# A change to a kernel

A Trainium2 kernel in Tile. Each change is traced through the code before it is run; then its result is given, and at the end why.

## The inputs

The reference program's inputs, by name, type and shape:

~~~text
x: float32 [6250, 256]
src: int32 [100000]
dst: int32 [100000]
edge_weight: float32 [100000]
L0_gnn_W0: float32 [256, 256]
L0_gnn_b0: float32 [256]
L0_gnn_g0: float32 [256]
L0_gnn_beta0: float32 [256]
L0_gnn_W1: float32 [256, 256]
L0_gnn_b1: float32 [256]
L0_gnn_g1: float32 [256]
L0_gnn_beta1: float32 [256]
L0_ffn_Wr: float32 [256, 8]
L0_ffn_br: float32 [8]
L0_ffn_ln_g: float32 [8, 256]
L0_ffn_ln_b: float32 [8, 256]
L0_ffn_W1: float32 [8, 256, 1024]
L0_ffn_b1: float32 [8, 1024]
L0_ffn_W2: float32 [8, 1024, 256]
L0_ffn_b2: float32 [8, 256]
L1_gnn_W_self: float32 [256, 256]
L1_gnn_b_self: float32 [256]
L1_gnn_W_msg: float32 [256, 256]
L1_gnn_b_msg: float32 [256]
L1_gnn_ln_gamma: float32 [256]
L1_gnn_ln_beta: float32 [256]
L1_ffn_attention_mask: float32 [8, 1, 1, 512]
L1_ffn_wr: float32 [256, 1]
L1_ffn_br: float32 [1]
L1_ffn_w1: float32 [256, 1024]
L1_ffn_b1: float32 [1024]
L1_ffn_w2: float32 [1024, 256]
L1_ffn_b2: float32 [256]
~~~

## The kernel

This version passes the check below. Parts that the changes do not touch are left out, as marked.

~~~python
from contextlib import ExitStack
import concourse.bass as bass
import concourse.tile as tile
from concourse import mybir
F32 = mybir.dt.float32
F16 = mybir.dt.float16
I32 = mybir.dt.int32
AF = mybir.ActivationFunctionType
OP = mybir.AluOpType
AX = mybir.AxisListType
PSUM = bass.MemoryType.PSUM
N = 6250
D = 256
E = 100000
P = 128
NB = 49
NPAD = NB * P
SB = 256
NI = 25
R = 18
NR = (E + R - 1) // R
JG = 7
NJG = NB // JG
IC = NI * R
SX = 16.0
SW = 64.0
EPS = 1e-5
FAR = 16384
NE = 8
HID = 1024
TB = 256
REG = NPAD + TB
NBLK = 56
ROW = 2 * D + 8
NPERM = NE * REG + TB
WC1 = 2 * 2 * HID + 16
WCOL = WC1 + 8 * 2 * D + D
C2 = (E + P - 1) // P
KK = N // 2 - 1
SMB = 11
LEAD = 7
# ... lines 42 to 47 stand in the diff
def bc_rows(ap, n):
    return bass.AP(tensor=ap.tensor, offset=ap.offset, ap=[[0, n], [1, ap.shape[1]]])
class K:
    def __init__(self, ctx, tc, A):
        self.ctx, self.tc, self.nc, self.A = ctx, tc, tc.nc, A
    def pool(self, name, bufs=1, psum=False):
        if psum:
            return self.tc.tile_pool(name=name, bufs=bufs, space=PSUM)
        return self.tc.tile_pool(name=name, bufs=bufs)
    def consts(self):
        nc = self.nc
        cp = self.cp = self.ctx.enter_context(self.pool("cp"))
        wk = self.ctx.enter_context(self.pool("cwk"))
        def iota(name, shape, pattern, base, cm, dt):
            f = cp.tile(shape, F32, name=name + "f")
            nc.gpsimd.iota(f, pattern=pattern, base=base, channel_multiplier=cm,
                           allow_small_or_imprecise_dtypes=True)
            if dt == F32:
                return f
            h = cp.tile(shape, F16, name=name)
            nc.vector.tensor_copy(h, f)
            return h
        self.pidx = iota("pidx", [P, 1], [[0, 1]], 0, 1, F32)
        jp = iota("jp", [P, P], [[1, P]], 0, -1, F32)
        self.jblk = iota("jblk", [P, NB], [[1, NB]], 0, 0, F32)
        self.iotaB = iota("iotaB", [P, NBLK], [[1, NBLK]], 0, 0, F32)
        self.iotaS = iota("iotaS", [P, SB], [[1, SB]], 0, 0, F16)
        self.identf = cp.tile([P, P], F32, name="identf")
        nc.vector.tensor_scalar(self.identf, jp, 0.0, None, op0=OP.is_equal)
        self.ident = cp.tile([P, P], F16, name="ident")
        nc.vector.tensor_scalar(self.ident, jp, 0.0, None, op0=OP.is_equal)
        self.stri = cp.tile([P, P], F16, name="stri")
        nc.vector.tensor_scalar(self.stri, jp, 0.0, None, op0=OP.is_gt)
        self.ltf = cp.tile([P, P], F32, name="ltf")
        nc.vector.tensor_scalar(self.ltf, jp, 0.0, None, op0=OP.is_lt)
        self.ones = cp.tile([P, P], F16, name="ones")
        nc.vector.memset(self.ones, 1.0)
        self.mhalf = cp.tile([P, 16], F32, name="mhalf")
        nc.vector.memset(self.mhalf, -0.5)
    def rsqrt(self, out, var, n, eps, scale=1.0):
        nc = self.nc
        t = self.wk.tile([P, n], F32, name=f"rs{n}")
        s2 = 1.0 / (scale * scale)
        nc.vector.tensor_scalar(t, var, s2, eps * s2, op0=OP.mult, op1=OP.add)
        nc.gpsimd.tensor_tensor(out, t, self.mhalf[:, :n], op=OP.pow)
    def norm0(self):
        nc, tc = self.nc, self.tc
        self.X0F = tc.dram_tile([NPAD, D], F32, name="X0F")
        self.wk = self.wk0
        G = JG
        for g in range(NB // G):
            xb = self.wk.tile([P, G, D], F32, name="xb", bufs=2)
            nc.sync.dma_start(xb, self.A["x"][g * G * P:(g + 1) * G * P, :].rearrange("(c p) f -> p c f", p=P))
            st = self.wk.tile([P, G, 6], F32, name="st0")
            mv = self.wk.tile([P, G, 2], F32, name="mv0")
            for c in range(G):
                nc.vector.bn_stats(st[:, c, :], xb[:, c, :])
                nc.vector.bn_aggr(mv[:, c, :], st[:, c, :])
            rs = self.wk.tile([P, G], F32, name="rs0")
            self.rsqrt(rs, mv[:, :, 1], G, EPS, SX)
            nm = self.wk.tile([P, G], F32, name="nm0")
            nc.vector.scalar_tensor_tensor(nm, mv[:, :, 0], -1.0, rs, op0=OP.mult, op1=OP.mult)
            xf = self.wk.tile([P, G, D], F32, name="xf", bufs=2)
            for c in range(G):
                nc.scalar.activation(xf[:, c, :], xb[:, c, :], AF.Identity, bias=nm[:, c:c + 1], scale=rs[:, c:c + 1])
            hs = self.x0hl[:, g * G:(g + 1) * G, :]
            nc.vector.tensor_copy(hs[:, :, 0:D], xf)
            nc.vector.tensor_sub(hs[:, :, D:2 * D], xf, hs[:, :, 0:D])
            nc.sync.dma_start(self.X0F[g * G * P:(g + 1) * G * P, :].rearrange("(c p) f -> p c f", p=P), xf)
        nc.vector.memset(self.x0hl[:, :, 2 * D:2 * D + 1], 1.0)
    def windows(self, pool, ps):
        nc, A = self.nc, self.A
        NH = A["heads"].shape[1]
        hi = pool.tile([P, NH], I32, name="hi")
        nc.sync.dma_start(hi, A["heads"])
        hf = pool.tile([P, NH], F32, name="hf")
        nc.vector.tensor_copy(hf, hi)
        edge = pool.tile([P, NB], F32, name="edge")
        nc.vector.tensor_scalar(edge, self.jblk, float(P), None, op0=OP.mult)
        cm = pool.tile([P, NB, NH], F32, name="cm")
        nc.vector.tensor_tensor(cm, bc(hf[:, None, :], [P, NB, NH]), bc(edge[:, :, None], [P, NB, NH]), op=OP.is_lt)
# ... lines 129 to 142 left out
    def bucket_consts(self, pool):
        nc = self.nc
        def iota(name, shape, pattern, base):
            f = pool.tile(shape, F32, name=name + "f", tag="iof")
            nc.gpsimd.iota(f, pattern=pattern, base=base, channel_multiplier=0, allow_small_or_imprecise_dtypes=True)
# ... lines 148 to 152 left out
    def buckets(self, pool, ps, g):
        nc = self.nc
        js = slice(g * JG, (g + 1) * JG)
# ... lines 156 to 160 left out
        sl = pool.tile([P, JG, R], F16, name="sl")
        nc.vector.scalar_tensor_tensor(sl, ti, -256.0, src, op0=OP.mult, op1=OP.add)
# ... lines 163 to 166 left out
        nc.vector.tensor_tensor(v, tj, bc(self.jblk[:, js, None], [P, JG, R]), op=OP.is_equal)
# ... lines 168 to 170 left out
        full = [P, JG, NI, R]
        nc.vector.tensor_tensor(B, bc(sb[:, :, None, :], full), bc(self.iotaI[:, None], full), op=OP.is_equal)
        BS = pool.tile([P, JG, 2 * NI, R], F16, name="BS")
        nc.vector.tensor_tensor(BS[:, :, 0:NI], B, bc(sl[:, :, None, :], full), op=OP.mult)
        nc.vector.tensor_tensor(BS[:, :, NI:2 * NI], B, bc(dl[:, :, None, :], full), op=OP.mult)
        po = ps.tile([P, JG, 2 * NI], F32, name="po")
        for t in range(JG):
# ... lines 178 to 188 left out
            nc.vector.tensor_tensor(oh, bc(rk[:, None, :], [P, P, R]), self.iotaL, op=OP.is_equal)
# ... lines 190 to 205 left out
    def split(self, out_hi, out_lo, src, scale, tmp):
        nc = self.nc
        nc.vector.tensor_scalar(out_hi, src, scale, None, op0=OP.mult)
        nc.vector.scalar_tensor_tensor(out_lo, src, scale, out_hi, op0=OP.mult, op1=OP.subtract)
# ... lines 210 to 240 left out
    def mp_pools(self, ctx, b=False):
# ... lines 242 to 244 left out
        self.px = ctx.enter_context(self.pool("px", 1, True))
        self.wa = ctx.enter_context(self.pool("wa", 3))
        self.wp = ctx.enter_context(self.pool("wp", 2))
    def p4_pools(self, ctx):
        self.pa = ctx.enter_context(self.pool("pa", 2, True))
        self.p4 = ctx.enter_context(self.pool("p4", 1, True))
        self.px = ctx.enter_context(self.pool("px4", 1, True))
        self.pf = ctx.enter_context(self.pool("pf", 2, True))
        self.py = ctx.enter_context(self.pool("py", 1, True))
        self.wr = ctx.enter_context(self.pool("wr", 1))
        self.w4 = ctx.enter_context(self.pool("w4", 1))
    def build(self, i, g):
        nc = self.nc
        js = slice(g * JG, (g + 1) * JG)
        d = self.wa.tile([P, P, JG], F16, name="dm")
        nc.vector.tensor_tensor(d, bc(self.slD[:, i, None, js], [P, P, JG]), self.iotaD, op=OP.is_equal)
        at = self.wa.tile([P, JG, SB], F16, name="at")
        for t in range(JG):
            if t % 2 == 0:
                p = self.pt.tile([P, 2, SB], F32, name="pa")
            s = self.wa.tile([P, SB], F16, name="sm", bufs=SMB)
            nc.vector.tensor_scalar(s, self.iotaS, self.slS[:, i, g * JG + t:g * JG + t + 1], None, op0=OP.is_equal)
            nc.tensor.matmul(p[:, t % 2, :], d[:, :, t], s, start=True, stop=True)
            if t % 2 or t == JG - 1:
                nc.scalar.copy(at[:, t - t % 2:t + 1, :], p[:, 0:t % 2 + 1, :])
            if t == JG - 1:
                nc.sync.dma_start(self.AT[i, :, js, :], at)
            yield at
    def apply(self, i, j, at, xhl, extra, acc):
        nc = self.nc
        for h in range(2):
            w = at[:, j % JG, h * P:(h + 1) * P]
# ... lines 277 to 287 left out
    def tr(self, uh):
        nc = self.nc
        pT = self.px.tile([P, 2, 2, P], F16, name="pT")
# ... lines 291 to 298 left out
    def linear(self, uT, W, brow):
        nc = self.nc
        ph = self.px.tile([P, D], F32, name="ph")
        nc.tensor.matmul(ph, self.ones, brow, start=True, stop=False)
        for k in range(2):
            for a, b in ((0, 0), (0, 1), (1, 0)):
                nc.tensor.matmul(ph, uT[:, a, k, :], W[:, k, b, :], start=False, stop=(k == 1 and a == 1))
        return ph
    def stats(self, ph, eps):
# ... lines 308 to 310 left out
        nc.vector.bn_stats(st, ph)
# ... lines 312 to 315 left out
    def spread(self, todo, n, gen, slots):
        for k in slots:
            todo.setdefault(n + k, []).append(gen)
    def run_todo(self, todo, n=None):
        for m in (sorted(todo) if n is None else [n]):
            for f in todo.pop(m, []):
                next(f, None)
    SLOTS_A = (-12, 9, 11, 13, 15, 17, 26, 28, 30, 32, 35)
    SLOTS_B = (-12, 1, 2, 6, 7, 11, 13, 14, 16, 17, 20, 21, 23, 24, 27, 30, 31, 33, 36, 38, 40, 43, 45)
    def layer_a(self):
        ats = {}
        def builds():
            for i in range(NI):
                for g in range(NJG):
                    for at in self.build(i, g):
                        ats[i, g] = at
                        yield
        b = builds()
        for _ in range(LEAD):
            next(b, None)
        prep = self.prep_experts()
        todo = {}
        for n in range(NI * NB):
            i, j = divmod(n, NB)
            if j == 0:
                acc = [self.pu.tile([P, D + 2], F32, name=f"acc{h}") for h in range(2)]
                for h in range(2):
                    if 2 * i + h < NB:
                        self.spread(todo, n + NB + 15 * h, self.post_a(2 * i + h, acc[h]), self.SLOTS_A)
            next(b, None)
            self.apply(i, j, ats[i, j // JG], self.x0hl, 1, acc)
            self.run_todo(todo, n)
            if n > 2 * NB and n % 8 == 0:
                next(prep, None)
        self.run_todo(todo)
        for _ in prep:
            pass
    def layer_b(self):
        nc = self.nc
        ats = {}
        def load(m):
            if m < NI * NJG:
                i, g = divmod(m, NJG)
                at = self.wa.tile([P, JG, SB], F16, name="at2", bufs=5)
                nc.sync.dma_start(at, self.AT[i, :, g * JG:(g + 1) * JG, :])
                ats[i, g] = at
        for m in range(4):
            load(m)
        todo = {}
        for n in range(NI * NB):
            i, j = divmod(n, NB)
            if j == 0:
                acc = [self.pu.tile([P, D + 2], F32, name=f"acc{h}") for h in range(2)]
                for h in range(2):
                    if 2 * i + h < NB:
                        self.spread(todo, n + NB + 24 * h, self.post_b(2 * i + h, acc[h]), self.SLOTS_B)
# ... lines 372 to 374 left out
            self.run_todo(todo, n)
        self.run_todo(todo)
    def post_a(self, blk, acc):
# ... lines 378 to 394 left out
        ph = self.linear(uT, self.W0, self.b0)
        yield
        t, mv = self.stats(ph, EPS * (SX * SW) ** 2)
        yield
        rs = wp.tile([P, 1], F32, name="rs")
        nc.gpsimd.tensor_tensor(rs, t, self.mhalf[:, :1], op=OP.pow)
        yield
        hn = wp.tile([P, D], F32, name="hn")
        nc.vector.tensor_scalar(hn, ph, mv[:, 0:1], rs, op0=OP.subtract, op1=OP.mult)
        yield
        nc.gpsimd.tensor_mul(hn, hn, self.g0)
        nc.gpsimd.tensor_add(hn, hn, self.be0)
        yield
        hh = wp.tile([P, D], F32, name="h")
        nc.scalar.activation(hh, hn, AF.Silu)
        nc.scalar.activation(self.x1hl[:, blk, 0:D], hh, AF.Copy, scale=SX)
        hs = wp.tile([P, D], F32, name="hs")
        nc.scalar.activation(hs, hh, AF.Copy, scale=SX)
        nc.gpsimd.tensor_sub(self.x1hl[:, blk, D:2 * D], hs, self.x1hl[:, blk, 0:D])
        nc.sync.dma_start(self.H1F[blk * P:(blk + 1) * P, :], hs)
    def post_b(self, blk, acc):
        nc, wp = self.nc, self.wp
        rows = slice(blk * P, (blk + 1) * P)
# ... lines 418 to 431 left out
        ph = self.linear(uT, self.W1, self.b1)
        yield
        t, mv = self.stats(ph, EPS * (SX * SW) ** 2)
        yield
        rs = wp.tile([P, 1], F32, name="rs")
        nc.gpsimd.tensor_tensor(rs, t, self.mhalf[:, :1], op=OP.pow)
        yield
        hn = wp.tile([P, D], F32, name="hn")
        nc.vector.tensor_scalar(hn, ph, mv[:, 0:1], rs, op0=OP.subtract, op1=OP.mult)
        yield
        nc.gpsimd.tensor_mul(hn, hn, self.g1)
        nc.gpsimd.tensor_add(hn, hn, self.be1)
        yield
        hh = wp.tile([P, D], F32, name="h")
        nc.scalar.activation(hh, hn, AF.Silu)
# ... lines 447 to 453 left out
        rs = wp.tile([P, 1], F32, name="rs")
        nc.gpsimd.tensor_tensor(rs, t, self.mhalf[:, :1], op=OP.pow)
        yield
        nm = wp.tile([P, 1], F32, name="nm")
        nc.vector.scalar_tensor_tensor(nm, mv[:, 0:1], -1.0, rs, op0=OP.mult, op1=OP.mult)
        xt = wp.tile([P, D], F32, name="xt")
        nc.scalar.activation(xt, x1, AF.Identity, bias=nm, scale=rs)
        yield
        t, mv = self.stats(xt, EPS)
        rs = wp.tile([P, 1], F32, name="rs")
        nc.gpsimd.tensor_tensor(rs, t, self.mhalf[:, :1], op=OP.pow)
        yield
        pX = self.px.tile([P, 2, P], F32, name="pX")
# ... lines 467 to 472 left out
        nc.vector.tensor_scalar(rs2, rs, SX, None, op0=OP.mult)
# ... lines 474 to 478 left out
        pr = self.px.tile([P, 24], F32, name="pr")
# ... lines 480 to 482 left out
        rf = wp.tile([P, ROW // 2], F32, name="row", bufs=3)
# ... lines 484 to 495 left out
        nc.vector.tensor_tensor(oh, bc(e2[:, :, None], [P, 2, 8]), bc(self.jblk[:, None, 0:8], [P, 2, 8]), op=OP.is_equal)
# ... lines 497 to 509 left out
        nc.vector.tensor_tensor(oh, oh, bc(t8[:, None, :], [P, 2, 8]), op=OP.mult)
        pf = wp.tile([P, 2], F32, name="pf")
        nc.vector.tensor_reduce(pf, oh, op=OP.add, axis=AX.X)
        pi = wp.tile([P, 2], I32, name="pi", bufs=3)
# ... lines 514 to 519 left out
        for k in range(2):
# ... lines 521 to 523 left out
            self.scat.append(st)
        yield
    def expert_bias(self, pool, ps):
        nc, A = self.nc, self.A
        lb = pool.tile([P, NE, 2], F32, name="elb", bufs=1)
        nc.sync.dma_start(lb, A["elb"])
        b1 = pool.tile([P, NE, 8], F32, name="eb1", bufs=1)
        nc.sync.dma_start(b1, A["eb1"])
        bo = pool.tile([P, NE, 8], F32, name="ebo", bufs=1)
# ... lines 533 to 535 left out
        for e in range(NE):
            f = pool.tile([P, 2, HID], F32, name="ebw", bufs=2)
            nc.sync.dma_start(f, A["ew1"][e].rearrange("(k p) h -> p k h", p=P))
            pb = ps.tile([P, 8], F32, name="pb", bufs=1)
# ... lines 540 to 546 left out
    def prep_experts(self):
# ... lines 548 to 553 left out
        for e in range(NE):
            for k in range(2):
# ... lines 556 to 560 left out
                nc.vector.scalar_tensor_tensor(h[:, 1], f, gs[:, e, k:k + 1], h[:, 0], op0=OP.mult, op1=OP.subtract)
# ... lines 562 to 572 left out
    def block_map(self, pool, ps):
# ... lines 574 to 592 left out
        full = [P, NBLK, 8]
        ge = pool.tile(full, F32, name="ge")
        nc.vector.tensor_tensor(ge, bc(self.iotaB[:, :, None], full), bc(cu[:, None, :], full), op=OP.is_ge)
        eb = pool.tile([P, NBLK], F32, name="eb")
        nc.vector.tensor_reduce(eb, ge, op=OP.add, axis=AX.X)
        nc.vector.tensor_tensor(ge, ge, bc(nb[:, None, :], full), op=OP.mult)
# ... lines 599 to 616 left out
    def experts(self):
        nc, tc = self.nc, self.tc
        W, XR, XT, HH, IDX, WT = {}, {}, {}, {}, {}, {}
        def load(b):
# ... lines 621 to 624 left out
            XR[b] = self.wx.tile([P, 2, ROW // 2], F32, name="xrw", bufs=4)
            nc.sync.dma_start(XR[b], self.PERM[bass.ds(r, TB), :].rearrange("(m p) c -> p m c", p=P))
            for n, (o, m) in enumerate(((0, WC1), (WC1, WCOL))):
                w = self.wx.tile([P, (m - o) // 2], F32, name=f"wt{n}", bufs=3)
                W[b, n] = w.bitcast(F16)
                nc.sync.dma_start(w, self.WPK[bass.ds(e, 1), :, o // 2:m // 2].rearrange("e p c -> p (e c)"))
        def turn(b):
# ... lines 632 to 641 left out
            XT[b] = self.wx.tile([P, 2, 2, TB], F16, name="xT", bufs=2)
# ... lines 643 to 649 left out
            WT[b] = self.wx.tile([P, 2], F32, name="wtok", bufs=3)
# ... lines 651 to 655 left out
            IDX[b] = self.wx.tile([P, 2], I32, name="ti", bufs=3)
            nc.vector.tensor_scalar(IDX[b], z, -1.0, None, op0=OP.add)
        def hidden(b):
            w = W[b, 0]
            bias = w[:, 4 * HID:WC1].bitcast(F32)
            HH[b] = self.wx.tile([P, 2, 8, TB], F16, name="hh", bufs=2)
            for c in range(0, 8, 2):
                ph = self.ph.tile([P, 2, TB], F32, name="ph")
                hf = self.wx.tile([P, 2, TB], F32, name="hf", bufs=3)
                for d in range(2):
                    n = 0
                    for k in range(2):
                        for a, q in ((0, 0), (0, 1), (1, 0)):
                            o = (k * 2 + q) * HID + (c + d) * P
                            nc.tensor.matmul(ph[:, d, :], w[:, o:o + P], XT[b][:, a, k, :], start=(n == 0), stop=(n == 5))
                            n += 1
                for d in range(2):
                    nc.scalar.activation(hf[:, d, :], ph[:, d, :], AF.Gelu, bias=bias[:, c + d:c + d + 1],
                                         scale=1.0 / (SX * SW))
                nc.vector.tensor_copy(HH[b][:, 0, c:c + 2, :], hf)
                nc.vector.tensor_sub(HH[b][:, 1, c:c + 2, :], hf, HH[b][:, 0, c:c + 2, :])
        def out(b):
            w, hh = W[b, 1], HH[b]
            for m in range(2):
                py = self.py.tile([P, D], F32, name="py")
# ... lines 681 to 686 left out
                y = self.wx.tile([P, D], F32, name="yo", bufs=4)
# ... lines 688 to 695 left out
        for b in range(NBLK + 1):
            if b < NBLK:
# ... lines 698 to 700 left out
                next(prep, None)
            if b:
                out(b - 1)
        for _ in prep:
            pass
    def prep4(self):
# ... lines 707 to 720 left out
        self.gam, self.bet = self.vec(b4, "gam"), self.vec(b4, "bet")
        self.wrv, self.brv = self.vec(b4, "wrv"), self.vec(b4, "brv")
# ... lines 723 to 725 left out
        self.b_sm = self.row2(b4, tw, ["bself", "bmsg"], SX * SW)
# ... lines 727 to 732 left out
        nc.vector.tensor_scalar(self.Wm, f, SW / SU, None, op0=OP.mult)
        self.Ws = b4.tile([P, 2, 2, D], F16, name="Ws")
        self.F1 = b4.tile([P, 2, 2, HID], F16, name="F1")
        self.F2 = b4.tile([P, 8, 2, D], F16, name="F2")
        for src, dst, k, c in [("wst", self.Ws, 2, 2)] + [("fw1", self.F1, 2, 1)] + [("fw2", self.F2, 8, 4)]:
            w = A[src].rearrange("(k p) n -> p k n", p=P)
            for o in range(0, k, c):
                f = tw.tile([P, c, w.shape[2]], F32, name=f"f{src}")
                nc.sync.dma_start(f, w[:, o:o + c, :])
                yield
                self.split(dst[:, o:o + c, 0], dst[:, o:o + c, 1], f, SW, None)
                yield
        f = tw.tile([P, P, OT], F32, name="iof")
        nc.gpsimd.iota(f, pattern=[[1, P], [0, OT]], base=0, channel_multiplier=0, allow_small_or_imprecise_dtypes=True)
        self.iotaO = b4.tile([P, P, OT], F16, name="iotaO")
        nc.vector.tensor_copy(self.iotaO, f)
        self.ws = b4.tile([P, NB], F32, name="ws")
        self.mask = b4.tile([P, NB], F32, name="mask")
    def norm2(self):
        nc = self.nc
        self.wk = self.w2
        for g in range(NB // JG):
            rows = slice(g * JG * P, (g + 1) * JG * P)
            xb = self.w2.tile([P, JG, D], F32, name="xb2", bufs=3)
            nc.sync.dma_start(xb, self.X1F[rows, :].rearrange("(c p) f -> p c f", p=P))
            st = self.w2.tile([P, JG, 6], F32, name="st2")
            mv = self.w2.tile([P, JG, 2], F32, name="mv2")
            for c in range(JG):
                nc.vector.bn_stats(st[:, c, :], xb[:, c, :])
                nc.vector.bn_aggr(mv[:, c, :], st[:, c, :])
            rs = self.w2.tile([P, JG], F32, name="rs2")
            self.rsqrt(rs, mv[:, :, 1], JG, EPS, SX)
            nm = self.w2.tile([P, JG], F32, name="nm2")
            nc.vector.scalar_tensor_tensor(nm, mv[:, :, 0], -1.0, rs, op0=OP.mult, op1=OP.mult)
            xf = self.w2.tile([P, JG, D], F32, name="xf2", bufs=2)
            for c in range(JG):
                nc.scalar.activation(xf[:, c, :], xb[:, c, :], AF.Identity, bias=nm[:, c:c + 1], scale=rs[:, c:c + 1])
            nc.scalar.dma_start(self.XN2[rows, :].rearrange("(c p) f -> p c f", p=P), xf)
    @staticmethod
    def chunk_range(j):
        import math
        per = E * P / N
        def slack(m):
            t = min(max(m * P / N, 0.0), 1.0)
            return 4.2 * math.sqrt(E * t * (1 - t)) + 32
        lo = max(0, math.floor((per * j - slack(j)) / P))
        hi = min(C2, math.ceil((per * (j + 1) + slack(j + 1)) / P))
        return lo, hi
    def flag2(self, pool, ps):
        nc = self.nc
        rng = [self.chunk_range(j) for j in range(NB)]
        lo = pool.tile([P, C2], F32, name="clo")
        hi = pool.tile([P, C2], F32, name="chi")
        runs = []
        for c in range(C2):
            js = [j for j in range(NB) if rng[j][0] <= c < rng[j][1]]
            v = (js[0] * P, (js[-1] + 1) * P)
            assert js == list(range(js[0], js[-1] + 1))
            if runs and runs[-1][2] == v:
                runs[-1][1] = c + 1
            else:
                runs.append([c, c + 1, v])
        for a, b, v in runs:
            nc.gpsimd.memset(lo[:, a:b], float(v[0]))
            nc.gpsimd.memset(hi[:, a:b], float(v[1]))
        pad = pool.tile([P, C2], F32, name="cpad")
        nc.vector.tensor_scalar(pad, self.dstf, float(FAR), None, op0=OP.is_equal)
        nc.vector.tensor_tensor(lo, self.dstf, lo, op=OP.is_ge)
        nc.vector.tensor_tensor(hi, self.dstf, hi, op=OP.is_lt)
        nc.vector.tensor_mul(lo, lo, hi)
        nc.vector.tensor_add(lo, lo, pad)
        c = pool.tile([P, 1], F32, name="fc2")
        nc.vector.tensor_reduce(c, lo, op=OP.add, axis=AX.X)
        ch = pool.tile([P, 1], F16, name="fh2")
        nc.vector.tensor_copy(ch, c)
        pf = ps.tile([P, 1], F32, name="pc")
        nc.tensor.matmul(pf, self.ones, ch, start=True, stop=True)
        self.fl2 = self.cp.tile([P, 1], I32, name="fl2")
        nc.vector.tensor_scalar(self.fl2, pf, float(C2 * P), None, op0=OP.is_equal)
    def rsq(self, out, v, n):
# ... lines 813 to 830 stand in the diff
            blocks += [(G, q) for q in range(n)]
        if agg is not None:
            for j, (G, q) in enumerate(blocks):
                if q == 0:
                    gen = self.group(G)
                    next(gen)
                u = self.w4.tile([P, D], F32, name="u4", bufs=2)
                nc.sync.dma_start(u, agg[j * P:(j + 1) * P, 0:D])
                nc.vector.tensor_scalar(u, u, SU, None, op0=OP.mult)
                for _ in self.post2(G, q, u):
                    pass
                if q == G["n"] - 1:
                    for _ in gen:
                        pass
            return
        rng = [self.chunk_range(j) for j in range(NB)]
        raw, ring, todo = {}, {}, {}
        nxt = [0, 0]
        def gathers(upto):
            while nxt[0] < min(upto, C2):
                c = nxt[0]
                raw[c] = self.wr.tile([P, D], F32, name="raw", bufs=RAW)
                nc.gpsimd.indirect_dma_start(out=raw[c], out_offset=None, in_=self.XN2,
                                             in_offset=bass.IndirectOffsetOnAxis(ap=self.srci[:, c:c + 1], axis=0))
                nxt[0] += 1
        def weighted(upto):
            while nxt[1] < min(upto, C2):
                c = nxt[1]
                gathers(c + RAW)
                t, w, f = self.wr.tile([P, 2, D], F16, name="rows", bufs=RING), self.w8[:, c:c + 1], raw.pop(c)
                nc.scalar.activation(t[:, 0, :], f, AF.Copy, scale=w)
                nc.vector.scalar_tensor_tensor(t[:, 1, :], f, w, t[:, 0, :], op0=OP.mult, op1=OP.subtract)
                ring[c] = t
                nxt[1] += 1
        hot = {}
        def onehots():
            for j in range(NB):
                lo, hi = rng[j]
                dr = self.w4.tile([P, 32], F16, name="dr", bufs=3)
# ... lines 870 to 884 stand in the diff
                gen = self.group(G)
                next(gen)
            lo, hi = rng[j]
# ... lines 888 to 921 stand in the diff
        u = agg
        if len(agg.shape) == 3:
            t = w4.tile([P, D], F32, name="t4")
# ... lines 925 to 931 stand in the diff
        for k in range(2):
            for a in range(2):
# ... lines 934 to 945 stand in the diff
            for a, b in ((0, 0), (0, 1), (1, 0)):
# ... lines 947 to 956 stand in the diff
        G["ph"] = self.p4.tile([P, 4, D], F32, name="ph4")
        G["st"] = w4.tile([P, 4, 6], F32, name="st4")
# ... lines 959 to 1026 stand in the diff
            pf = self.pf.tile([P, 4 * P], F32, name="pf4")
            m = 0
            for k in range(2):
                for a, b in ((0, 0), (0, 1), (1, 0)):
# ... lines 1031 to 1042 stand in the diff
            for c in range(8):
# ... lines 1044 to 1055 stand in the diff
        last = self.ws[:, NB - 1:NB]
        v = pool.tile([P, 1], F32, name="sv")
        nc.vector.tensor_scalar(v, self.pidx, float(N - (NB - 1) * P), None, op0=OP.is_lt)
        nb = pool.tile([P, 1], F32, name="snb")
        nc.vector.tensor_scalar(nb, v, -big, big, op0=OP.mult, op1=OP.add)
        nc.vector.tensor_mul(last, last, v)
        nc.vector.tensor_add(last, last, nb)
        key = pool.tile([P, 1], I32, name="skey")
        nc.vector.memset(key, 0)
        i16 = pool.tile([P, 15], I32, name="si16")
        nc.gpsimd.iota(i16, pattern=[[1, 15]], base=1, channel_multiplier=0)
        full = [P, 15, NB]
        def to_float(bits, key, n):
            s = pool.tile([P, n], I32, name=f"sb{n}")
            nc.vector.tensor_scalar(s, key, 31, -1, op0=OP.arith_shift_right, op1=OP.bitwise_xor)
            nc.vector.tensor_scalar(s, s, -2 ** 31, None, op0=OP.bitwise_or)
            nc.vector.tensor_tensor(bits, s, key, op=OP.bitwise_xor)
        for r in range(8):
            sh = 28 - 4 * r
            cand = pool.tile([P, 15], I32, name="scand")
            nc.vector.tensor_scalar(cand, i16, sh, None, op0=OP.logical_shift_left)
            nc.vector.tensor_tensor(cand, cand, bc(key, [P, 15]), op=OP.bitwise_or)
            th = pool.tile([P, 15], I32, name="sth")
            to_float(th, cand, 15)
            cm = pool.tile(full, F16, name="scm")
            nc.vector.tensor_tensor(cm, bc(self.ws[:, None, :], full), bc(th.bitcast(F32)[:, :, None], full), op=OP.is_ge)
            ct = pool.tile([P, 15], F16, name="sct")
            with nc.allow_low_precision(reason="counts up to 49 are exact"):
                nc.vector.tensor_reduce(ct, cm, op=OP.add, axis=AX.X)
            pc = ps.tile([P, 64], F32, name="pc")
            nc.tensor.matmul(pc[:, 0:15], self.ones, ct, start=True, stop=True)
            ok = pool.tile([P, 15], F32, name="sok")
            nc.vector.tensor_scalar(ok, pc[:, 0:15], float(KK), None, op0=OP.is_ge)
            m = pool.tile([P, 1], F32, name="sm")
            nc.vector.tensor_reduce(m, ok, op=OP.add, axis=AX.X)
            mi = pool.tile([P, 1], I32, name="smi")
            nc.vector.tensor_copy(mi, m)
            nc.vector.tensor_scalar(mi, mi, sh, None, op0=OP.logical_shift_left)
            nc.vector.tensor_tensor(key, key, mi, op=OP.bitwise_or)
        tb = pool.tile([P, 1], I32, name="stb")
        to_float(tb, key, 1)
        t = tb.bitcast(F32)
        gt = pool.tile([P, NB], F32, name="sgt")
        nc.vector.tensor_scalar(gt, self.ws, t, None, op0=OP.is_gt)
        eq = pool.tile([P, NB], F16, name="seq")
        nc.vector.tensor_scalar(eq, self.ws, t, None, op0=OP.is_equal)
        c1 = pool.tile([P, 1], F32, name="sc1")
        nc.vector.tensor_reduce(c1, gt, op=OP.add, axis=AX.X)
        c2 = pool.tile([P, 1], F16, name="sc2")
        nc.vector.tensor_copy(c2, c1)
        pc = ps.tile([P, 64], F32, name="pc")
        nc.tensor.matmul(pc[:, 63:64], self.ones, c2, start=True, stop=True)
        need = pool.tile([P, 1], F32, name="sneed")
        nc.vector.tensor_scalar(need, pc[:, 63:64], -1.0, float(KK), op0=OP.mult, op1=OP.add)
        pe = ps.tile([P, 64], F32, name="pc")
        nc.tensor.matmul(pe[:, 0:NB], self.ones, eq, start=True, stop=True)
        one = pool.tile([P, NB], F32, name="sone")
        nc.vector.memset(one, 1.0)
        inc = pool.tile([P, NB], F32, name="sinc")
        nc.vector.tensor_tensor_scan(inc, one, pe[:, 0:NB], 0.0, OP.mult, OP.add)
        nc.vector.tensor_tensor(inc, inc, pe[:, 0:NB], op=OP.subtract)
        pr = ps.tile([P, 64], F32, name="pc")
        nc.tensor.matmul(pr[:, 0:NB], self.stri, eq, start=True, stop=True)
        nc.vector.tensor_tensor(inc, inc, pr[:, 0:NB], op=OP.add)
        ok = pool.tile([P, NB], F32, name="sok2")
        nc.vector.tensor_scalar(ok, inc, need, None, op0=OP.is_lt)
        nc.vector.tensor_mul(ok, ok, eq)
        nc.vector.tensor_add(self.mask, gt, ok)
    def finish(self, pool, out):
        nc = self.nc
        for b in range(NB):
            o = pool.tile([P, D], F32, name="of", bufs=6)
            nc.vector.scalar_tensor_tensor(o, self.yw[:, b, :], self.mask[:, b:b + 1], self.base[:, b, :],
                                           op0=OP.mult, op1=OP.add)
            n = min(P, N - b * P)
            (nc.sync if b % 2 else nc.scalar).dma_start(out[b * P:b * P + n, :], o[0:n, :])
    def slow_agg(self, row, col, table, weighted):
        nc, tc = self.nc, self.tc
        with self.pool("sl", 1) as q, self.pool("slp", 1, True) as ps:
            z = q.tile([P, 10, 260], F32, name="z")
# ... lines 1136 to 1176 left out
    def slow_posts(self, post):
        for b in range(NB):
            acc = self.wp.tile([P, D + 1], F32, name="sacc")
            self.nc.sync.dma_start(acc, self.AGG[b * P:(b + 1) * P, 0:D + 1])
            for _ in post(b, acc):
                pass
def body(tc, A):
    with ExitStack() as ctx:
# ... lines 1185 to 1199 left out
        with ExitStack() as c1:
# ... lines 1201 to 1212 left out
            with k.pool("tw") as tw:
                k.W0 = k.lin_weights(big, tw, "w0t", SW)
                k.W1 = k.lin_weights(big, tw, "w1t", SW)
                k.b0 = k.row2(big, tw, ["b0"], SX * SW)
                k.b1 = k.row2(big, tw, ["b1"], SX * SW)
                k.g0, k.be0, k.g1, k.be1 = (k.vec(big, n) for n in ("g0", "be0", "g1", "be1"))
                f = tw.tile([P, P, JG], F32, name="idf")
                nc.gpsimd.iota(f, pattern=[[1, P], [0, JG]], base=1, channel_multiplier=0,
# ... lines 1221 to 1243 left out
            with k.pool("bx1") as bx1:
# ... lines 1245 to 1253 left out
                with cmp.Else(), ExitStack() as c2:
# ... lines 1255 to 1258 left out
                    for _ in k.prep_experts():
# ... lines 1260 to 1273 left out
        with ExitStack() as c1:
            b4 = k.b4 = c1.enter_context(k.pool("b4"))
            with ExitStack() as c2:
# ... lines 1277 to 1279 left out
                nc.gpsimd.iota(k.trash2, pattern=[[P, 2]], base=NPAD + 1, channel_multiplier=1,
                               allow_small_or_imprecise_dtypes=True)
                k.pt = c2.enter_context(k.pool("ptx", 1, True))
                k.ph = c2.enter_context(k.pool("phx", 4, True))
# ... lines 1284 to 1289 left out
            k.base = b4.tile([P, NB, D], F32, name="base")
# ... lines 1291 to 1307 left out
def layout(inputs):
# ... lines 1309 to 1315 left out
    dw = np.concatenate([dst, np.full(pad, FAR, dst.dtype)]).reshape(NR, R)
    win = np.concatenate([sw, dw], 1)
    tail = np.concatenate([np.zeros((P, R), src.dtype), np.full((P, R), FAR, dst.dtype)], 1)
    a["win"] = np.concatenate([win, tail], 0)
    nh = -(-NR // P)
    a["heads"] = np.concatenate([dw[:, 0], np.full(nh * P - NR, FAR, dst.dtype)]).reshape(P, nh)
# ... lines 1322 to 1324 left out
    for n in ("b0", "g0", "b1", "g1"):
# ... lines 1326 to 1333 left out
    fl = lambda t, v, n: np.concatenate([t, np.full(n - E, v, t.dtype)])
# ... lines 1335 to 1341 left out
    a["gam"], a["bet"] = g("L1_gnn_ln_gamma")[None], g("L1_gnn_ln_beta")[None]
    a["wrv"], a["brv"] = np.ascontiguousarray(g("L1_ffn_wr").T), g("L1_ffn_br")[None]
# ... lines 1344 to 1347 left out
def kernel(**inputs):
    import numpy as _np
    import concourse.bacc as _bacc
    from concourse.bass_utils import run_bass_kernel_spmd as _run
# ... lines 1352 to 1362 left out
~~~

## The check

Each version is built for the chip and then run in the instruction-level simulator with its race detector on. The run must end, and the outputs must be finite and agree with the reference within bounds. A version can fail by a data race, a semaphore race, a deadlock, NaN or inf, wrong values, a read of memory that it has not written, or a refusal by the build. The simulator fills memory that was never written with NaN and refuses most reads of bytes that still belong to an earlier tile. Tile gives a tile its slot at its first write; tiles of one tag take their slots in the order in which the code first writes them, while other ready work may be reordered; a deadlock over slots is found when the kernel is built.

## Change 1, to the kernel above

~~~diff
--- before.py
+++ after.py
@@ -42,6 +42,7 @@
 OT = 8
 RING = 44
 RAW = 10
+HOTS = 2
 SU = 8.0
 def bc(ap, shape):
     return ap.to_broadcast(shape)
@@ -813,18 +814,35 @@
         nc = self.nc
         i = self.w4.tile([P, n], I32, name=f"rqi{n}")
         nc.vector.tensor_scalar(i, v.bitcast(I32), 1, None, op0=OP.arith_shift_right)
+        yield 1
         nc.vector.tensor_scalar(i, i, -1.0, float(0x5F3759DF), op0=OP.mult, op1=OP.add)
+        nc.vector.tensor_scalar(v, v, -0.5, None, op0=OP.mult)
+        yield 1
         y = i.bitcast(F32)
         s = self.w4.tile([P, n], F32, name=f"rqs{n}")
         for _ in range(4):
             nc.vector.tensor_mul(s, y, y)
+            yield 1
             nc.vector.tensor_mul(s, s, v)
-            nc.vector.tensor_scalar(s, s, -0.5, 1.5, op0=OP.mult, op1=OP.add)
-            nc.vector.tensor_mul(out, y, s)
+            yield 1
+            nc.vector.scalar_tensor_tensor(out, s, 1.5, y, op0=OP.add, op1=OP.mult)
+            yield 1
             y = out
+    def acquire(self, name):
+        while name in self.locks:
+            yield 1
+        self.locks.add(name)
+    def at(self, todo, n, gen):
+        todo.setdefault(n, []).append(gen)
+    def tick(self, todo, n):
+        for gen in todo.pop(n, []):
+            d = next(gen, None)
+            if d:
+                self.at(todo, n + d, gen)
     GS = [4] * 12 + [1]
     def part4(self, agg=None):
         nc = self.nc
+        self.locks = set()
         blocks = []
         for g, n in enumerate(self.GS):
             G = {"g": g, "n": n, "b0": sum(self.GS[:g])}
@@ -870,15 +888,15 @@
                 nc.vector.tensor_scalar(dr[:, 0:hi - lo], self.dstf[:, lo:hi], float(-P * j), None, op0=OP.add)
                 for c0 in range(lo, hi, OT):
                     T = min(OT, hi - c0)
-                    d = self.w4.tile([P, P, OT], F16, name="d4", bufs=3)
+                    d = self.w4.tile([P, P, OT], F16, name="d4", bufs=HOTS + 2)
                     nc.vector.tensor_tensor(d[:, :, 0:T], bc(dr[:, None, c0 - lo:c0 - lo + T], [P, P, T]),
                                             self.iotaO[:, :, 0:T], op=OP.is_equal)
                     hot[j, c0] = d
                     yield
         hots = onehots()
-        next(hots)
+        for _ in range(HOTS):
+            next(hots)
         n = 0
-        busy = 0
         weighted(rng[0][1])
         for j, (G, q) in enumerate(blocks):
             if q == 0:
@@ -888,34 +906,26 @@
             nhi = rng[j + 1][1] if j + 1 < NB else C2
             pa = self.pa.tile([P, 2, D], F32, name="pa4")
             end = n + hi - lo
-            self.spread(todo, end, self.post2(G, q, pa), self.SLOTS_P)
+            self.at(todo, end - 6, self.post2(G, q, pa))
             if q == G["n"] - 1:
-                t = end + self.SLOTS_P[-1] + 1
-                sl = [t + k for k in self.SLOTS_G]
-                t = max(sl[-1] + 3, busy)
-                z = (G["n"] + 1) // 2
-                sl += [t + 2 * k for k in range(2 * z)]
-                t = sl[-1] + 2
-                sl += [t + 4 * k for k in range(8 + 2 * G["n"])]
-                busy = sl[-1] + 1
-                self.spread(todo, 0, gen, sl)
+                self.at(todo, end + 18, gen)
             for c in range(lo, hi):
                 if (c - lo) % OT == 0:
                     next(hots, None)
                     d = hot.pop((j, c))
                 weighted(hi + -(-(nhi - hi) * (c - lo + 1) // (hi - lo)))
                 nc.tensor.matmul(pa, d[:, :, (c - lo) % OT], ring[c], start=(c == lo), stop=(c == hi - 1))
-                self.run_todo(todo, n)
+                self.tick(todo, n)
                 n += 1
-        self.run_todo(todo)
-    SLOTS_P = (-6, 2, 4, 7, 12, 17)
-    SLOTS_G = (-8, 0, 1, 3, 6, 9, 14, 18, 20, 22)
+        while todo:
+            self.tick(todo, n)
+            n += 1
     def post2(self, G, q, agg):
         nc, w4 = self.nc, self.w4
         j = G["b0"] + q
         x = w4.tile([P, D], F32, name="xn4", bufs=2)
         nc.sync.dma_start(x, self.XN2[j * P:(j + 1) * P, :])
-        yield
+        yield 8
         xh = w4.tile([P, 2, D], F16, name="xh4")
         nc.scalar.copy(xh[:, 0, :], x)
         nc.vector.tensor_sub(xh[:, 1, :], x, xh[:, 0, :])
@@ -925,7 +935,8 @@
             nc.scalar.copy(t, agg[:, 0, :])
             u = w4.tile([P, D], F32, name="u4", bufs=2)
             nc.vector.tensor_tensor(u, t, agg[:, 1, :], op=OP.add)
-        yield
+        yield 2
+        yield from self.acquire("px")
         pT = self.px.tile([P, 2 * D], F32, name="pT")
         px = pT[:, 0:D].bitcast(F16).rearrange("p (a k c) -> p a k c", a=2, k=2)
         pu = pT[:, D:2 * D].rearrange("p (k c) -> p k c", k=2)
@@ -934,12 +945,15 @@
                 nc.tensor.transpose(px[:, a, k, :], xh[:, a, k * P:(k + 1) * P], self.ident)
         for k in range(2):
             nc.tensor.transpose(pu[:, k, :], u[:, k * P:(k + 1) * P], self.identf)
-        yield
+        yield 3
         xT = w4.tile([P, 2, 2, P], F16, name="xT4")
         nc.scalar.copy(xT, px)
         uT = w4.tile([P, 2, P], F32, name="uT4")
         nc.scalar.copy(uT, pu)
-        yield
+        self.locks.remove("px")
+        yield 5
+        if q == 0:
+            yield from self.acquire("ph")
         ph = G["ph"][:, q, :]
         nc.tensor.matmul(ph, self.ones, self.b_sm, start=True, stop=False, skip_group_check=True)
         for k in range(2):
@@ -947,10 +961,10 @@
                 nc.tensor.matmul(ph, xT[:, a, k, :], self.Ws[:, k, b, :], start=False, stop=False, skip_group_check=True)
         for k in range(2):
             nc.tensor.matmul(ph, uT[:, k, :], self.Wm[:, k, :], start=False, stop=(k == 1), skip_group_check=True)
-        yield
+        yield 5
         nc.vector.bn_stats(G["st"][:, q, :], ph)
+        yield 1
         nc.vector.bn_aggr(G["mv"][:, q, :], G["st"][:, q, :])
-        yield
     def group(self, G):
         nc, w4 = self.nc, self.w4
         n, b0 = G["n"], G["b0"]
@@ -959,68 +973,88 @@
         G["mv"] = w4.tile([P, 4, 2], F32, name="mv4")
         yield
         full = [P, n, D]
+        half = [slice(q, min(q + 2, n)) for q in range(0, n, 2)]
         sc = SX * SW
+        yield from self.acquire("chain")
         x2 = w4.tile([P, 4, D], F32, name="x2g")
         x3 = x2[:, 0:n, :]
         nc.sync.dma_start(x3, self.X1F[b0 * P:(b0 + n) * P, :].rearrange("(c p) f -> p c f", p=P))
-        yield
         v = w4.tile([P, 4], F32, name="v4")
         nc.vector.tensor_scalar(v[:, 0:n], G["mv"][:, 0:n, 1], EPS * sc * sc, None, op0=OP.add)
+        yield 1
         rs = w4.tile([P, 4], F32, name="r4")
-        self.rsq(rs[:, 0:n], v[:, 0:n], n)
-        yield
+        yield from self.rsq(rs[:, 0:n], v[:, 0:n], n)
         hn = w4.tile([P, 4, D], F32, name="hn4")
         for q in range(n):
             nc.vector.tensor_scalar(hn[:, q, :], G["ph"][:, q, :], G["mv"][:, q, 0:1], rs[:, q:q + 1],
                                     op0=OP.subtract, op1=OP.mult)
+            yield 1
+        self.locks.remove("ph")
         h = hn[:, 0:n, :]
-        yield
-        nc.vector.tensor_tensor(h, h, bc(self.gam[:, None, :], full), op=OP.mult)
-        nc.vector.tensor_tensor(h, h, bc(self.bet[:, None, :], full), op=OP.add)
-        yield
+        for w, op in ((self.gam, OP.mult), (self.bet, OP.add)):
+            for i in half:
+                nc.vector.tensor_tensor(hn[:, i], hn[:, i], bc(w[:, None, :], [P, i.stop - i.start, D]), op=op)
+                yield 1
+        yield 2
         nc.scalar.activation(h, h, AF.Gelu)
-        yield
-        nc.vector.tensor_tensor(x3, x3, h, op=OP.add)
+        yield 4
         st = w4.tile([P, 4, 6], F32, name="st5")
         mv = w4.tile([P, 4, 2], F32, name="mv5")
+        for i in half:
+            nc.vector.tensor_tensor(x2[:, i], x2[:, i], hn[:, i], op=OP.add)
+            yield 1
         for q in range(n):
             nc.vector.bn_stats(st[:, q, :], x3[:, q, :])
+            yield 1
+        for q in range(n):
             nc.vector.bn_aggr(mv[:, q, :], st[:, q, :])
-        yield
+        yield 1
         s2 = 1.0 / (SX * SX)
         nc.vector.tensor_scalar(v[:, 0:n], mv[:, 0:n, 1], s2, EPS * s2, op0=OP.mult, op1=OP.add)
+        yield 1
         rs = w4.tile([P, 4], F32, name="r5")
-        self.rsq(rs[:, 0:n], v[:, 0:n], n)
+        yield from self.rsq(rs[:, 0:n], v[:, 0:n], n)
         nm = w4.tile([P, 4], F32, name="nm5")
         nc.vector.scalar_tensor_tensor(nm[:, 0:n], mv[:, 0:n, 0], -1.0, rs[:, 0:n], op0=OP.mult, op1=OP.mult)
-        yield
+        yield 1
         z = w4.tile([P, 4, D], F32, name="z4")
         zz = z[:, 0:n, :]
+        zh = w4.tile([P, 4, 2, D], F16, name="zh4")
         for q in range(n):
             nc.scalar.activation(z[:, q, :], x3[:, q, :], AF.Identity, bias=nm[:, q:q + 1], scale=rs[:, q:q + 1])
-        zh = w4.tile([P, 4, 2, D], F16, name="zh4")
+            if q % 2:
+                yield 1
+        yield 1
         nc.scalar.copy(zh[:, 0:n, 0, :], zz)
-        yield
-        nc.vector.tensor_tensor(zh[:, 0:n, 1, :], zz, zh[:, 0:n, 0, :], op=OP.subtract)
-        yield
-        nc.vector.scalar_tensor_tensor(self.base[:, b0:b0 + n, :], zz, 1.0 / SX, x3, op0=OP.mult, op1=OP.add)
-        sc1 = w4.tile([P, D], F32, name="scr4")
-        for q in range(n):
-            nc.vector.scalar_tensor_tensor(sc1, z[:, q, :], 1.0 / SX, self.wrv, op0=OP.mult, op1=OP.mult,
-                                           accum_out=self.ws[:, b0 + q:b0 + q + 1])
-        nc.vector.tensor_scalar(self.ws[:, b0:b0 + n], self.ws[:, b0:b0 + n], self.brv[:, 0:1], None, op0=OP.add)
-        yield
+        yield 3
+        for i in half:
+            nc.vector.tensor_tensor(zh[:, i, 1, :], z[:, i], zh[:, i, 0, :], op=OP.subtract)
+            yield 1
         zT = w4.tile([P, 2, 2, 4 * P], F16, name="zT4")
+        yield from self.acquire("ffn")
         for q in range(0, n, 2):
             m = min(2, n - q)
+            yield from self.acquire("px")
             pT = self.px.tile([P, 2 * D], F32, name="pT").bitcast(F16).rearrange("p (a k c) -> p a k c", a=2, k=2)
             for e in range(m):
                 for a in range(2):
                     for k in range(2):
                         nc.tensor.transpose(pT[:, a, k, e * P:(e + 1) * P], zh[:, q + e, a, k * P:(k + 1) * P], self.ident)
-            yield
+            yield 2
             nc.scalar.copy(zT[:, :, :, q * P:(q + m) * P], pT[:, :, :, 0:m * P])
-            yield
+            self.locks.remove("px")
+            yield 1
+        for i in half:
+            nc.vector.scalar_tensor_tensor(self.base[:, b0 + i.start:b0 + i.stop, :], z[:, i], 1.0 / SX, x2[:, i],
+                                           op0=OP.mult, op1=OP.add)
+            yield 1
+        sc1 = w4.tile([P, D], F32, name="scr4")
+        for q in range(n):
+            nc.vector.scalar_tensor_tensor(sc1, z[:, q, :], 1.0 / SX, self.wrv, op0=OP.mult, op1=OP.mult,
+                                           accum_out=self.ws[:, b0 + q:b0 + q + 1])
+            yield 1
+        nc.vector.tensor_scalar(self.ws[:, b0:b0 + n], self.ws[:, b0:b0 + n], self.brv[:, 0:1], None, op0=OP.add)
+        self.locks.remove("chain")
         N4 = n * P
         hh = w4.tile([P, 2, 8, 4 * P], F16, name="hh4")
         for c in range(8):
@@ -1031,12 +1065,15 @@
                     nc.tensor.matmul(pf[:, 0:N4], self.F1[:, k, b, c * P:(c + 1) * P], zT[:, a, k, 0:N4],
                                      start=(m == 0), stop=(m == 5))
                     m += 1
+                    if m == 3:
+                        yield 2
             hf = w4.tile([P, 4 * P], F32, name="hf4", bufs=2)
             act = dict(bias=self.fb1[:, c:c + 1], scale=1.0 / sc)
             nc.scalar.activation(hf[:, 0:N4], pf[:, 0:N4], AF.Gelu_apprx_tanh, **act)
             nc.scalar.activation(hh[:, 0, c, 0:N4], pf[:, 0:N4], AF.Gelu_apprx_tanh, **act)
             nc.vector.tensor_sub(hh[:, 1, c, 0:N4], hf[:, 0:N4], hh[:, 0, c, 0:N4])
-            yield
+            yield 1
+        yield 2
         for q in range(n):
             py = self.py.tile([P, D], F32, name="py4")
             nc.tensor.matmul(py, self.ones, self.fb2, start=True, stop=False)
@@ -1044,12 +1081,12 @@
                 for a, b in ((0, 0), (0, 1), (1, 0)):
                     nc.tensor.matmul(py, hh[:, a, c, q * P:(q + 1) * P], self.F2[:, c, b, :], start=False,
                                      stop=(c == 7 and a == 1))
-                if c == 3:
-                    yield
+                if c % 2:
+                    yield 2
             y = w4.tile([P, D], F32, name="yw4", bufs=2)
             nc.vector.tensor_scalar(y, py, self.ws[:, b0 + q:b0 + q + 1], 1.0 / SW, op0=OP.mult, op1=OP.mult)
             nc.sync.dma_start(self.YW[(b0 + q) * P:(b0 + q + 1) * P, :], y)
-            yield
+        self.locks.remove("ffn")
     def select(self, pool, ps):
         nc = self.nc
         big = -3.0e38
~~~

### Trace

1. The hunks, in order.
 - `HOTS = 2`: a new constant.
 - `rsq`: becomes a generator and scales `v` in place by -0.5. It touches tags `rqi{n}` and `rqs{n}`.
 - `acquire`, `at`, `tick`, `self.locks`: scheduling at trace time only. No hardware semaphore is involved.
 - `onehots`: `d4` goes from 3 to `HOTS + 2` = 4 buffers, with two primed `next(hots)`.
 - `part4` loop: `post2` is queued at `end - 6` and the group generator at `end + 18`. `SLOTS_P` and `SLOTS_G` go.
 - `post2`: delays as yields, lock `px` around `pT`, lock `ph` for q == 0, and a `yield 1` between `bn_stats` and `bn_aggr`.
 - `group`: locks `chain`, `ph`, `px`, `ffn`; elementwise work in halves; `base`/`ws` moved after the transposes; FFN yields. Tags include `x2g`, `v4`, `mv4`, `hn4`, `z4`, `zh4`, `zT4`, `hh4`; PSUM tags are `ph4`, `pT`, `pf4`, `py4`.

2. `rsq` arithmetic. Before: out = y*(1.5 - 0.5*v*y*y). Now `v` becomes -0.5v, `s` = y*y*v, and `scalar_tensor_tensor(out, s, 1.5, y, add, mult)` gives (s + 1.5)*y, the same value. Does the in-place scaling spoil the bit trick? The shift that reads `v.bitcast(I32)` is issued before `v` is scaled, so it reads the unscaled value. The second use rewrites `v` from `mv` first. Both callers use `yield from`. The operands are plain fp32 SBUF views on VectorE, which is legal.

3. `tick`. It pops the list for n and resumes each generator in list order; a returned d puts it at the back of list n + d. All d are at least 1, so no entry lands in the popped list. Could an entry be queued in the past and make `while todo` endless? The entry is `end - 6`. For block 0, lo = 0 and slack(1) is about 4.2*44.8 + 32 = 220, so hi = ceil(2268/128) = 18 and end - 6 = 12 > 0. For block 48, lo is 766 and hi 782, length 16. No entry is in the past.

4. `d4`. Two masks are primed, and each use first calls `next(hots, None)`, so three are live at the pop. Four slots hold them. The extra slot is 128*8*2 = 2048 bytes per partition, which is small; the total cannot be formed from the printed lines.

5. `post2` timing with free locks, e being its block's `end`. It starts at e-6; `yield 8` gives e+2 (`xh4`, `t4`, `u4`); `yield 2` gives e+4 (transposes); `yield 3` gives e+7 (copies, px released); `yield 5` gives e+12 (matmuls into `ph`); `yield 5` gives e+17 (`bn_stats`); `yield 1` gives e+18 (`bn_aggr` into `G["mv"][:, q, :]`). `pa` is read at e+2, before block j+2 writes that slot, since block j+1 takes at least 16 ticks.

6. When does the group first read `mv`? `next(gen)` at q == 0 runs it up to its bare `yield`, which only creates `ph4`, `st4` and `mv4`. It resumes at `end + 18`, takes `chain`, starts the `x2g` load and issues at once:
 `nc.vector.tensor_scalar(v[:, 0:n], G["mv"][:, 0:n, 1], EPS * sc * sc, None, op0=OP.add)`.
 That is the same tick as the last block's `bn_aggr`. Which comes first in the list?

7. The list for e+18 is filled in this order. `self.at(todo, end + 18, gen)` runs at the head of the last block of the group, before its chunk loop. The `post2` entry is appended only inside tick e+17, when it returns 1 after `bn_stats`. So `gen` stands ahead of this `post2` in the list, and `tick` resumes `gen` first. Could `gen` be held by a lock? For group 0, `chain` has never been taken, so `acquire("chain")` yields nothing. Could `post2` be ahead of this timetable? No yield is shorter than listed, and a wait on `px` would only make it later.

8. Numbers for group 0: n = 4, blocks 0 to 3. The aggregates of q = 0, 1, 2 were issued one or more blocks earlier. At tick e+18 of block 3 the `v4` instruction reads columns 0 to 3 of `mv4`, while `bn_aggr(G["mv"][:, 3, :], ...)` is traced after it. Tile takes dependencies from traced order, so the later write becomes a write-after-read behind this read, and nothing puts it first. Column 3 of the first `mv4` tile has then never been written under that tile: it holds the fill, or bytes of whatever tile owned the space before. In the passing version `SLOTS_P[-1]` was 17, with `bn_stats` and `bn_aggr` together in the stage at 12 or 17, and the group's `v` stage came at 18 or later, so the order held. The new `yield 1` removes that one tick of margin. This is a failure on every schedule.

9. `ph` lock. From e+18 the group still holds `ph4` for 1 + 14 (two `rsq` yields plus four rounds of three) + 4 = 19 ticks, released at e+37. The next q = 0 `post2` asks at e+L+12, with L from about 18 to 28, so it waits a few ticks at most. The next `xT4` write comes at e+L+L'+7, at least e+43, so the single `xT4` slot is not overtaken.

10. `chain` and `ffn`. `chain` is held from e+18 to about e+90, and `ffn` from about e+78 to e+148: 24 + 2 + 32 ticks plus the transposes and base work. A group arrives about every 85 to 110 ticks. `x2g`, `z4` and `zh4` are all read before `chain` goes, while `zT4` and `hh4` are written and read under `ffn`. Lock order is chain, ffn, px, and `post2` never keeps `px` while waiting for `ph`, so no circular hold appears.

11. Slow path (`agg` given): `post2` runs to its end before `for _ in gen`, so `mv` is complete there and every lock is free when requested. The scheduled path is the one with the inverted order.

12. Weighing. Arithmetic, locks and slots hold. The certain fault is the read of `mv4` column 3 ahead of its `bn_aggr` in the same tick's list, met first in group 0. It should appear as a read of bytes not written for that tile. NaN spreading from it through `rs` is the second reading of the same fault; wrong values would be a third.

Verdict before the run: it reads memory that it has not written, or goes out of bounds (chance of passing: 5 in 100).

### Result

The version read memory that it had not written, or went out of bounds.

~~~text
RuntimeError: Attempt to read data for sbuf tensor mv4_46537 (id: 8292) accessed memory that's potentially conflicting with
  - wt1_45387 (line 629, 
~~~

## Trying a fix

Steps 7 and 8 found it: mv4_46537 (id: 8292) is the `mv4` tile read before its last `bn_aggr`. Line 629 belongs to wt1_45387, the expert weight tile whose bytes conflict; the message is cut after it. The repair must tie the group's start to the aggregates already issued.

~~~diff
--- before.py
+++ after.py
@@ -966,4 +966,5 @@
         yield 1
         nc.vector.bn_aggr(G["mv"][:, q, :], G["st"][:, q, :])
+        G["left"] -= 1
     def group(self, G):
         nc, w4 = self.nc, self.w4
@@ -972,8 +973,11 @@
         G["st"] = w4.tile([P, 4, 6], F32, name="st4")
         G["mv"] = w4.tile([P, 4, 2], F32, name="mv4")
+        G["left"] = n
         yield
         full = [P, n, D]
         half = [slice(q, min(q + 2, n)) for q in range(0, n, 2)]
         sc = SX * SW
+        while G["left"]:
+            yield 1
         yield from self.acquire("chain")
         x2 = w4.tile([P, 4, D], F32, name="x2g")
~~~

The group now passes its wait only after all n `bn_aggr` calls are traced, even if a lock delays `post2`. It holds no lock but `ph`, taken by its q == 0 `post2`, while it waits, and blocks other than q == 0 need no `ph`, so no circle forms. For group 0 the start moves from e+18 to e+19, `ph` goes at e+38, still before the next `xT4` write at e+43. No tile is added. A second fault hidden behind the first, or a space total, is the remaining risk. Chance of passing: 86 in 100.

The patched version passed the check.

The run confirms that no read of `mv4` now precedes its `bn_aggr`; the patched version was not run on a chip. The patch cures the fault. It gives up one tick before `chain` and the `x2g` load; queuing the group at `end + 19` is another place, though unguarded against a late `post2`. The forecast's "next `xT4` write at e+43" is step 9's lower bound: blocks 4 and 5 have 24 chunks each, so group 0 gives e+55.

## Why change 1 failed

The rule comes from the code and the message: for most reads, bytes of a tile may be read only where the write that fills them is traced first, and Tile takes dependencies in traced order. Before the change, fixed slots protected these lines: both statistics instructions stood in slot 17 and the `v4` stage in slot 18.

A chip would be harmed too: the traced read comes first, so the later write waits behind it, and `rs` of the fourth block is computed from stale bytes.

The trace in hindsight. Steps 5 to 8 decided it, and the message confirms them. These slips do not bear on the verdict.
- Step 8, "in the stage at 12 or 17": both statistics instructions were in 17; 12 was the matmuls.
- Step 9, "L from about 18 to 28": block 48 has length 16, as step 3 counted. By the step's timetable its request comes at e+28 and waits 9 ticks for e+37.
- Step 10, "about every 85 to 110 ticks": the last group comes 16 ticks after the one before and waits for `chain` until about e+90; four middle blocks of 28 chunks make 112.

The patched version's pass bears out the step's view of locks and slots, since it keeps them and only starts the group a tick later.

To carry over. When fixed slots become self-timed generators, add up each producer's yields, and any wait for a lock, to its last write and compare them with the consumer's start; on a tie, check which entry joined the tick's list first.
